# A change to a kernel

A Trainium2 kernel in raw Bass. Each change is traced through the code before it is run; then its result is given, and at the end why.

## The reference

~~~python
import numpy as np
import jax
import jax.numpy as jnp
def _softmax(x, axis=-1):
    return jax.nn.softmax(x, axis=axis)
def _gelu(x):
    return jax.nn.gelu(x, approximate=True)
def _silu(x):
    return jax.nn.silu(x)
def _sigmoid(x):
    return jax.nn.sigmoid(x)
def _layernorm(x, axis=-1, eps=1e-05):
    m = jnp.mean(x, axis=axis, keepdims=True)
    v = jnp.var(x, axis=axis, keepdims=True)
    return (x - m) / jnp.sqrt(v + eps)
def _scatter_add(tgt, idx, src, axis=0):
    return tgt.at[idx].add(src)
def _segment_sum(src, seg, n):
    return jax.ops.segment_sum(src, seg, n)
kernel_name = 'mk_rec_standalone_d1_rec_r8_53cfa7'
def setup_inputs(seed: int=0):
    np.random.seed(seed)
    _w = jnp.asarray
    def _rec_inputs():
        import jax
        import jax.numpy as jnp
        _rk = jax.random.key(seed)
        r_x = -0.000392918 + 0.999932 * jax.random.normal(jax.random.fold_in(_rk, 1), (2048, 32, 64), jnp.float32)
        return r_x
    r_x = _rec_inputs()
    def _L0_rec_setup():
        import jax, jax.numpy as jnp
        import numpy as np
        BATCH = 1024
        NUM_FIELDS = 32
        EMBED_DIM = 64
        NUM_IX = NUM_FIELDS * (NUM_FIELDS - 1) // 2
        key = jax.random.key(seed)
        kx, kk = jax.random.split(key)
        x = jax.random.normal(kx, (BATCH, NUM_FIELDS, EMBED_DIM), dtype=jnp.float32)
        fan = EMBED_DIM + EMBED_DIM
        limit = float(np.sqrt(6.0 / fan))
        kernel = jax.random.uniform(kk, (EMBED_DIM, NUM_IX, EMBED_DIM), dtype=jnp.float32, minval=-limit, maxval=limit)
        return {'x': x, 'kernel': kernel}
    _L0_rec_all = _L0_rec_setup()
    _L0_rec_in = {k: v for k, v in _L0_rec_all.items() if k in ('kernel',)}
    del _L0_rec_all
    return {'r_x': r_x, 'L0_rec_kernel': _L0_rec_in['kernel']}
def reference(r_x, L0_rec_kernel):
    import jax
    import jax.numpy as jnp
    def _L0_rec_ref(x, kernel):
        import jax, jax.numpy as jnp
        import numpy as np
        BATCH = 1024
        NUM_FIELDS = 32
        EMBED_DIM = 64
        NUM_IX = NUM_FIELDS * (NUM_FIELDS - 1) // 2
        num_fields = x.shape[1]
        row, col = np.triu_indices(num_fields, k=1)
        p = x[:, row]
        q = x[:, col]
        out = jnp.einsum('bni,oni,bno->bn', p, kernel, q)
        return out
    y = _L0_rec_ref(r_x, L0_rec_kernel)
    return y
_drawn_inputs = setup_inputs
def setup_inputs(seed=0):
    import zlib
    import numpy as np
    out = dict(_drawn_inputs(seed))
    spreads = {}
    factors = {}
    for name, (base, spread) in spreads.items():
        noise = np.random.default_rng([zlib.crc32(name.encode()), seed]).standard_normal(out[name].shape)
        drawn = base * np.exp(spread * noise) if base else spread * noise
        out[name] = jnp.asarray(drawn.astype(out[name].dtype))
    for name, factor in factors.items():
        out[name] = (out[name] * factor).astype(out[name].dtype)
    return out
~~~

## The kernel

This version passes the check below.

~~~python
from contextlib import ExitStack
import concourse.bass as bass
from concourse import mybir
BATCH = 2048
FIELDS = 32
E = 64
PAIRS = FIELDS * (FIELDS - 1) // 2
NAT = 4
XT = (FIELDS - NAT) // 2
ROUNDS = XT // 2
SINGLE = XT - 1
TILES = 2 * SINGLE + 1
PLACES = SINGLE
CH = 512
CHUNKS = BATCH // CH
HB = BATCH // 2
BT = BATCH // 128
RW = NAT * E
PIECES = 4
PB = BT // PIECES
CORNER = NAT - 1
BLK = 4 * 128
KRING = 3
TBUF, PBUF = 3, 7
GROUP = SINGLE + 1
SUM_LAG = 2
ROW_LAG = 4
def steps(rows_after, tiles):
    out = []
    for t in tiles:
        out.append(("tile", t))
        out += [("row", r) for r, after in rows_after.items() if t in after]
    return out
EVEN_STEPS = steps({0: (0, 1, 3, 4), 1: (6, 7, 9, 10)}, range(0, SINGLE + 1))
ODD_STEPS = steps({2: (15, 16, 18, 19), 3: (21, 22, 23, 24)}, range(SINGLE + 1, TILES))
UNITS = []
for kind, n in EVEN_STEPS + ODD_STEPS:
    if kind == "tile":
        UNITS += [("tile", n, 0), ("tile", n, 1)]
    else:
        UNITS.append(("row", n, sum(u[:2] == ("row", n) for u in UNITS)))
NU = len(UNITS)
ROW_UNITS = [l for l, u in enumerate(UNITS) if u[0] == "row"]
CORNER_UNITS = CORNER * PIECES
T_OF = [l % TBUF for l in range(NU)]
if NU % TBUF == 1:
    T_OF[-1] = 1
P_OF = [l % PBUF for l in range(NU)]
SLOTS = [("row", 0), ("row", 0), 0, 1, 2, 3, 4, 5, ("row", 1), ("row", 1), 6, 7, 8, 9, 10, 11,
         12, SINGLE, SINGLE, 14, ("row", 2), ("row", 2), 15, 16, 17, 18, 19, 20,
         ("row", 3), ("row", 3), 21, 22, 23, 24, 25, 26]
BLOCKS = len(SLOTS) // 4
def slot_of(tile):
    return SLOTS.index(tile)
def last_unit_of_block(b):
    readers = SLOTS[4 * b:4 * b + 4]
    return max(l for l, u in enumerate(UNITS) if (u[:2] if u[0] == "row" else u[1]) in readers)
def last_unit_of_tile(tile):
    return UNITS.index(("tile", tile, 1))
def user_before(l, buffers):
    for back, units in ((0, range(l - 1, -1, -1)), (1, range(NU - 1, l, -1))):
        for m in units:
            if buffers[m] == buffers[l]:
                return back, m
def second_row(place, j):
    most = j if isinstance(j, int) else ROUNDS - 2
    return 0 if place + most < PLACES else (j + (place + 16 - PLACES)) // 16
def build(nc, x, xn, w, wc, out, out_rows):
    f32, f32r = mybir.dt.float32, mybir.dt.float32r
    ALU, ACT, AX = mybir.AluOpType, mybir.ActivationFunctionType, mybir.AxisListType
    ctx = ExitStack()
    with ctx:
        def sb(name, shape, dt=f32):
            return ctx.enter_context(nc.sbuf_tensor(name, shape, dt))
        def sem(name):
            return ctx.enter_context(nc.semaphore(name))
        xs = sb("xs", [128, XT + 2, BATCH])
        xnat = xs[:, XT:XT + 2, :].rearrange("p a b -> p (a b)").rearrange("p (t n) -> p t n", n=RW)
        stack = sb("stack", [128, 4 * BATCH], f32r)
        kraw = sb("kraw", [128, BLK])
        khi = sb("khi", [128, KRING, BLK], f32r)
        klo = sb("klo", [128, KRING, BLK], f32r)
        prod = sb("prod", [128, PBUF, HB])
        sums = sb("sums", [128, CH])
        row_sums = sb("row_sums", [128, 2, BT, 2, NAT])
        ones = sb("ones", [128, 64])
        tps = ctx.enter_context(nc.psum_tensor("tps", [128, TBUF, HB], f32))
        rps = ctx.enter_context(nc.psum_tensor("rps", [128, 2, CH], f32))
        first_x = list(range(ROUNDS - 1, XT))
        rest_x = list(range(ROUNDS - 2, -1, -1))
        corner_loaded = [sem("corner_a_half_loaded"), sem("corner_a_loaded"), sem("corner_b_loaded")]
        xnat_loaded = sem("xnat_loaded")
        x_loaded = {k: sem(f"x_loaded_{k}") for k in first_x}
        x_rest_loaded = sem("x_rest_loaded")
        kraw_loaded = sem("kraw_loaded")
        ones_zeroed = sem("ones_zeroed")
        ones_ready = sem("ones_ready")
        khi_ready = sem("khi_ready")
        klo_ready = sem("klo_ready")
        xtmp_ready = sem("xtmp_ready")
        xhi_ready = sem("xhi_ready")
        xlo_ready = sem("xlo_ready")
        t_ready = sem("t_ready")
        prod_ready = sem("prod_ready")
        tile_summed = sem("tile_summed")
        halves_added = sem("halves_added")
        row_sums_zeroed = sem("row_sums_zeroed")
        row_reduced = sem("row_reduced")
        sums_copied = sem("sums_copied")
        sums_stored = sem("sums_stored")
        rows_stored = [sem("even_rows_stored"), sem("odd_rows_stored")]
        def units_before(i):
            return NU * i + CORNER_UNITS
        def blocks_before(i):
            return BLOCKS * i + CORNER
        def halves_before(i):
            return 8 * i + 2 * CORNER
        def pieces_before(i):
            return 4 * PIECES * i + CORNER_UNITS
        def row_of(engine, i):
            return ROUNDS - 1 - i if isinstance(i, int) else engine.snap(i * -1 + (ROUNDS - 1))
        block = ctx.enter_context(nc.Block())
        @block.sync
        def _(sp):
            def load_corner(n):
                if n:
                    sp.wait_ge(klo_ready, n)
                for top in (0, E):
                    sp.dma_start(kraw[top:top + E, :RW], wc[n]).then_inc(kraw_loaded, 16)
            def load_block(i, b):
                sp.wait_ge(klo_ready, blocks_before(i) + b)
                for top in (0, E):
                    sp.dma_start(kraw[top:top + E, :], w[i, b]).then_inc(kraw_loaded, 16)
            def load_x(k):
                sp.dma_start(xs[:, k, :], x[k]).then_inc(x_loaded[k], 16)
            load_corner(0)
            sp.dma_start(xs[:, 0, :HB], x[XT, :, :HB]).then_inc(corner_loaded[0], 16)
            sp.dma_start(xs[:, 0, HB:], x[XT, :, HB:]).then_inc(corner_loaded[1], 16)
            load_corner(1)
            sp.dma_start(xs[0:E, 1, :], x[XT + 1, 0:E, :]).then_inc(corner_loaded[2], 16)
            load_corner(2)
            sp.dma_start(xnat, xn).then_inc(xnat_loaded, 16)
            for k in first_x[:2]:
                load_x(k)
            for b in range(BLOCKS):
                load_block(0, b)
                if b < 3:
                    for k in first_x[2 + 2 * b:4 + 2 * b]:
                        load_x(k)
                elif b < 6:
                    sp.wait_ge(xlo_ready, halves_before(0))
                    for k in rest_x[2 * (b - 3):2 * (b - 2)]:
                        sp.dma_start(xs[:, k, :], x[k]).then_inc(x_rest_loaded, 16)
            with sp.Fori(1, ROUNDS) as i:
                for b in range(BLOCKS):
                    load_block(i, b)
        @block.scalar
        def _(act):
            def split_half(k, odd, slot, h):
                src = slice(E * odd, E * odd + E)
                dst = slice(E * (1 - odd), E * (1 - odd) + E)
                at = slot * BATCH + h * HB
                source = xs[src, k, h * HB:(h + 1) * HB]
                nc.scalar.activation(stack[src, at:at + HB], source, ACT.Copy).then_inc(xtmp_ready, 1)
                nc.scalar.activation(stack[dst, at:at + HB], source, ACT.Copy).then_inc(xhi_ready, 1)
            def even_half(i, j, n, h, first):
                if h == 0:
                    if first:
                        act.wait_ge(t_ready, PIECES if n == 0 else CORNER_UNITS)
                        act.wait_ge(x_loaded[ROUNDS + i if n else j], 16)
                    else:
                        act.wait_ge(t_ready, units_before(i - 1) + last_unit_of_tile(SINGLE - 1 + n) + 1)
                split_half(ROUNDS + i if n else j, 0, n, h)
            def odd_half(i, j, n, h):
                if h == 0:
                    act.wait_ge(t_ready, units_before(i))
                split_half(ROUNDS + i if n else j, 1, 2 + n, h)
            def weights(i, b, back=0):
                n = b % KRING
                act.wait_ge(kraw_loaded, 32 * (blocks_before(i) + b + 1))
                if back == "corner":
                    act.wait_ge(t_ready, (b + 1) * PIECES)
                else:
                    act.wait_ge(t_ready, units_before(i - back) + last_unit_of_block((b - KRING) % BLOCKS) + 1)
                nc.scalar.activation(khi[:, n, :], kraw[:, :], ACT.Copy).then_inc(khi_ready, 1)
            def store_rows(i, odd):
                act.wait_ge(row_reduced, pieces_before(i) + 2 * PIECES * (odd + 1))
                act.dma_start(out_rows[i, odd], row_sums[:, odd]).then_inc(rows_stored[odd], 16)
            def store_sums(i, odd, first):
                act.wait_ge(tile_summed, TILES * i + (TILES if odd else GROUP))
                if not first or odd:
                    act.wait_ge(sums_stored, 16 * (2 * i + odd))
                nc.scalar.activation(sums[:, :], rps[:, odd, :], ACT.Copy).then_inc(sums_copied, 1)
                act.wait_ge(sums_copied, 2 * i + odd + 1)
                act.dma_start(out[2 * i + odd], sums[:, :]).then_inc(sums_stored, 16)
            def corner():
                for n in range(CORNER):
                    act.wait_ge(kraw_loaded, 32 * (n + 1))
                    nc.scalar.activation(khi[:, n, :RW], kraw[:, :RW], ACT.Copy).then_inc(khi_ready, 1)
                    for h in range(2):
                        act.wait_ge(corner_loaded[2 if n == 2 else max(n, h)], 16)
                        split_half(n // 2, n % 2, (0, 2, 1)[n], h)
            def even_part(i, j, first):
                weights(i, 2, "corner" if first else 1)
                odd_half(i, j, 0, 0)
                if not first:
                    store_sums(i - 1, 1, False)
                    store_rows(i - 1, 1)
                weights(i, 3)
                odd_half(i, j, 0, 1)
                weights(i, 4)
                odd_half(i, j, 1, 0)
                odd_half(i, j, 1, 1)
                weights(i, 5)
            def odd_part(i, following, j, last, first=False):
                weights(i, 6)
                if not last:
                    even_half(following, j, 0, 0, False)
                store_sums(i, 0, first)
                store_rows(i, 0)
                if not last:
                    even_half(following, j, 0, 1, False)
                weights(i, 7)
                if not last:
                    even_half(following, j, 1, 0, False)
                weights(i, 8)
                if not last:
                    even_half(following, j, 1, 1, False)
                    weights(following, 0, 1)
                    weights(following, 1, 1)
            corner()
            for h in range(2):
                even_half(0, ROUNDS - 1, 0, h, True)
                weights(0, h, "corner")
            for h in range(2):
                even_half(0, ROUNDS - 1, 1, h, True)
            act.wait_ge(row_reduced, CORNER_UNITS)
            for odd in range(2):
                act.dma_start(out_rows[ROUNDS, odd], row_sums[:, odd]).then_inc(rows_stored[odd], 16)
            even_part(0, ROUNDS - 1, True)
            act.wait_ge(x_rest_loaded, 16 * len(rest_x))
            odd_part(0, 1, ROUNDS - 2, False, True)
            even_part(1, ROUNDS - 2, False)
            with act.Fori(2, ROUNDS) as i:
                j = row_of(act, i)
                odd_part(i - 1, i, j, False)
                even_part(i, j, False)
            odd_part(ROUNDS - 1, ROUNDS, None, True)
            store_sums(ROUNDS - 1, 1, False)
            store_rows(ROUNDS - 1, 1)
            act.wait_ge(sums_stored, 16 * 2 * ROUNDS)
            for odd in range(2):
                act.wait_ge(rows_stored[odd], 16 * (ROUNDS + 1))
        @block.gpsimd
        def _(pool):
            nc.gpsimd.memset(row_sums[:, :, :, :, :], 0.0).then_inc(row_sums_zeroed, 1)
            nc.gpsimd.memset(ones[:, :], 0.0).then_inc(ones_zeroed, 1)
            pool.wait_ge(ones_zeroed, 1)
            nc.gpsimd.memset(ones[0:E, 32:33], 1.0).then_inc(ones_ready, 1)
            nc.gpsimd.memset(ones[E:2 * E, 33:34], 1.0).then_inc(ones_ready, 1)
            pool.wait_ge(ones_ready, 2)
            pool.wait_ge(row_sums_zeroed, 1)
            def low_half(k, odd, slot, h, nth):
                src = slice(E * odd, E * odd + E)
                at = slot * BATCH + h * HB
                pool.wait_ge(xtmp_ready, nth)
                nc.gpsimd.tensor_tensor(stack[src, at:at + HB], xs[src, k, h * HB:(h + 1) * HB],
                                        stack[src, at:at + HB].bitcast(f32), ALU.subtract).then_inc(xlo_ready, 1)
            def even_half(i, j, n, h):
                low_half(ROUNDS + i if n else j, 0, n, h, halves_before(i) + 2 * n + h + 1)
            def odd_half(i, j, n, h, blocks, pieces):
                pool.wait_ge(klo_ready, blocks)
                if not (isinstance(pieces, int) and pieces == 0):
                    pool.wait_ge(halves_added, 2 * pieces)
                low_half(ROUNDS + i if n else j, 1, 2 + n, h, halves_before(i) + 4 + 2 * n + h + 1)
                pool.wait_ge(xlo_ready, halves_before(i) + 4 + 2 * n + h + 1)
            def weights(i, b, cols=BLK, nth=None):
                n = b % KRING
                pool.wait_ge(khi_ready, blocks_before(i) + b + 1 if nth is None else nth)
                nc.gpsimd.tensor_tensor(klo[:, n, :cols], kraw[:, :cols], khi[:, n, :cols].bitcast(f32),
                                        ALU.subtract).then_inc(klo_ready, 1)
            def piece(i, n):
                l = ROW_UNITS[n]
                v = prod[:, P_OF[l], :].rearrange("p (n o) -> p n o", o=E)
                pool.wait_ge(prod_ready, units_before(i) + l + 1)
                for m, width in enumerate((E // 2, E // 4)):
                    if m:
                        pool.wait_ge(halves_added, 2 * (4 * PIECES * i + n) + 1)
                    nc.gpsimd.tensor_tensor(v[:, :, 0:width], v[:, :, 0:width], v[:, :, width:2 * width],
                                            ALU.add).then_inc(halves_added, 1)
            def even_part(i, j):
                blocks, pieces = blocks_before(i), 4 * PIECES * i
                weights(i, 2)
                piece(i, 0)
                piece(i, 1)
                odd_half(i, j, 0, 0, blocks + 3, pieces + 2)
                piece(i, 2)
                piece(i, 3)
                weights(i, 3)
                odd_half(i, j, 0, 1, blocks + 4, pieces + 4)
                piece(i, 4)
                weights(i, 4)
                piece(i, 5)
                odd_half(i, j, 1, 0, blocks + 5, pieces + 6)
                piece(i, 6)
                piece(i, 7)
                odd_half(i, j, 1, 1, blocks + 5, pieces + 8)
                weights(i, 5)
            def odd_part(i, following, j, last):
                weights(i, 6)
                if not last:
                    even_half(following, j, 0, 0)
                piece(i, 8)
                piece(i, 9)
                if not last:
                    even_half(following, j, 0, 1)
                piece(i, 10)
                weights(i, 7)
                piece(i, 11)
                if not last:
                    even_half(following, j, 1, 0)
                weights(i, 8)
                piece(i, 12)
                piece(i, 13)
                if not last:
                    even_half(following, j, 1, 1)
                    weights(following, 0)
                piece(i, 14)
                piece(i, 15)
                if not last:
                    weights(following, 1)
            for n in range(CORNER):
                weights(0, n, RW, n + 1)
            pool.wait_ge(xlo_ready, halves_before(0))
            even_half(0, ROUNDS - 1, 0, 0)
            weights(0, 0)
            even_half(0, ROUNDS - 1, 0, 1)
            weights(0, 1)
            even_half(0, ROUNDS - 1, 1, 0)
            even_half(0, ROUNDS - 1, 1, 1)
            even_part(0, ROUNDS - 1)
            with pool.Fori(1, ROUNDS) as i:
                j = row_of(pool, i)
                odd_part(i - 1, i, j, False)
                even_part(i, j)
            odd_part(ROUNDS - 1, ROUNDS, None, True)
        @block.tensor
        def _(pe):
            def x_parts(odd, place, j, c):
                at = 2 * odd * BATCH + c * CH + second_row(place, j) * BATCH
                return stack[:, at:at + CH] if isinstance(at, int) else stack[:, bass.ds(at, CH)]
            def tile_half(j, tile, h, buf):
                if tile == SINGLE:
                    terms = [(slot_of(tile), lambda c: stack[:, 2 * BATCH + c * CH:2 * BATCH + (c + 1) * CH]),
                             (slot_of(tile) + 1, lambda c: stack[:, BATCH + c * CH:BATCH + (c + 1) * CH])]
                else:
                    odd = int(tile > SINGLE)
                    terms = [(slot_of(tile), lambda c: x_parts(odd, tile - (SINGLE + 1) * odd, j, c))]
                passes = [(part, slot, x_of) for slot, x_of in terms for part in (khi, klo)]
                for m, (part, slot, x_of) in enumerate(passes):
                    at = slot % 4 * 128
                    for c in range(2):
                        last = nc.tensor.matmul(tps[:, buf, c * CH:(c + 1) * CH],
                                                part[:, slot // 4 % KRING, at:at + 128], x_of(2 * h + c),
                                                start=m == 0, stop=m == len(passes) - 1)
                return last
            def row_piece(stack_slot, ring, piece, buf, skip=0):
                for t in range(PB):
                    first = stack_slot * BATCH + (piece * PB + t) * 128
                    for part in (khi, klo):
                        last = nc.tensor.matmul(tps[:, buf, t * RW + skip * E:(t + 1) * RW],
                                                stack[:, first:first + 128], part[:, ring, skip * E:RW],
                                                start=part is khi, stop=part is klo)
                return last
            def unit(i, j, l, first):
                kind, n, h = UNITS[l]
                back, user = user_before(l, T_OF)
                pe.wait_ge(prod_ready, units_before(i) if first and back else units_before(i - back) + user + 1)
                slot = slot_of(n) if kind == "tile" else SLOTS.index(("row", n))
                if h == 0:
                    last_slot = slot + (n == SINGLE and kind == "tile")
                    pe.wait_ge(klo_ready, blocks_before(i) + last_slot // 4 + 1)
                half = h if kind == "tile" else h * 2 // PIECES
                need = None
                if kind == "row":
                    need = n
                elif n in (0, SINGLE, SINGLE + 1):
                    need = {0: 0, SINGLE: 2, SINGLE + 1: 2}[n]
                elif (n - (SINGLE + 1) * (n > SINGLE)) + ROUNDS - 1 >= PLACES:
                    need = 1 + 2 * (n > SINGLE)
                if need is not None:
                    pe.wait_ge(xhi_ready, halves_before(i) + 2 * need + half + 1)
                    pe.wait_ge(xlo_ready, halves_before(i) + 2 * need + half + 1)
                if kind == "tile":
                    last = tile_half(j, n, h, T_OF[l])
                else:
                    last = row_piece(n, slot // 4 % KRING, h, T_OF[l])
                last.then_inc(t_ready, 1)
            def sum_tile(i, tile, first):
                odd = int(tile > SINGLE)
                place = tile - GROUP * odd
                if place == 0 and not first:
                    pe.wait_ge(sums_copied, 2 * i - 1 + odd)
                l = last_unit_of_tile(tile)
                pe.wait_ge(prod_ready, units_before(i) + l + 1)
                for c in range(CHUNKS):
                    last = nc.tensor.matmul(rps[32 * c:32 * c + 32, odd, :],
                                            ones[:, 32 - 2 * place:64 - 2 * place],
                                            prod[:, P_OF[l - 1 + c // 2], c % 2 * CH:(c % 2 + 1) * CH],
                                            start=place == 0, stop=place == GROUP - 1 - odd)
                last.then_inc(tile_summed, 1)
            def sums_due(i, l, first):
                for tile in range(TILES):
                    second = tile
                    if last_unit_of_tile(second) + SUM_LAG == l:
                        sum_tile(i, tile, first)
            def round_(i, j, first):
                for l in range(NU):
                    unit(i, j, l, first)
                    if not first:
                        sums_due(i - 1, l + NU, False)
                    sums_due(i, l, first)
            for n in range(CORNER_UNITS):
                row, piece = n // PIECES, n % PIECES
                if n >= TBUF:
                    pe.wait_ge(prod_ready, n - TBUF + 1)
                pe.wait_ge(klo_ready, row + 1)
                pe.wait_ge(xhi_ready, 2 * row + piece * 2 // PIECES + 1)
                pe.wait_ge(xlo_ready, 2 * row + piece * 2 // PIECES + 1)
                row_piece((0, 2, 1)[row], row, piece, n % TBUF, row + 1).then_inc(t_ready, 1)
            pe.wait_ge(ones_ready, 2)
            round_(0, ROUNDS - 1, True)
            with pe.Fori(1, ROUNDS) as i:
                j = row_of(pe, i)
                round_(i, j, False)
            sum_tile(ROUNDS - 1, TILES - 1, False)
        @block.vector
        def _(dve):
            def reduce_row(buf, half, place, piece, terms, skip=0):
                v = prod[:, buf, :].rearrange("p (t c o) -> p t c o", c=NAT, o=E)[:, :, skip:, 0:terms]
                nc.vector.tensor_reduce(row_sums[:, half, piece * PB:(piece + 1) * PB, place, skip:], v,
                                        AX.X, ALU.add).then_inc(row_reduced, 1)
            def multiply_row(piece, tbuf, pbuf, skip=0):
                def of(a):
                    return a.rearrange("p (t n) -> p t n", n=RW)[:, :, skip * E:]
                nc.vector.tensor_tensor(of(prod[:, pbuf, :]), of(tps[:, tbuf, :]),
                                        xnat[:, piece * PB:(piece + 1) * PB, skip * E:],
                                        ALU.mult).then_inc(prod_ready, 1)
            def multiply_half(i, j, tile, h, tbuf, pbuf):
                b = slice(h * HB, (h + 1) * HB)
                if tile == SINGLE:
                    for rows, k in ((slice(0, E), j), (slice(E, 2 * E), ROUNDS + i)):
                        last = nc.vector.tensor_tensor(prod[rows, pbuf, :], tps[rows, tbuf, :],
                                                       xs[rows, k, b], ALU.mult)
                else:
                    place = tile if tile < SINGLE else tile - SINGLE - 1
                    second = second_row(place, j)
                    k = j + (place + 1) if isinstance(second, int) and not second else \
                        (j * (second * -1 + 1) + (place + 1)) % (XT + 2)
                    last = nc.vector.tensor_tensor(prod[:, pbuf, :], tps[:, tbuf, :], xs[:, k, b], ALU.mult)
                last.then_inc(prod_ready, 1)
            def unit(i, j, l, first):
                kind, n, h = UNITS[l]
                back, user = user_before(l, P_OF)
                if not (first and back):
                    if UNITS[user][0] == "tile":
                        dve.wait_ge(tile_summed, TILES * (i - back) + UNITS[user][1] + 1)
                    else:
                        dve.wait_ge(row_reduced, pieces_before(i - back) + ROW_UNITS.index(user) + 1)
                dve.wait_ge(t_ready, units_before(i) + l + 1)
                if kind == "tile":
                    multiply_half(i, j, n, h, T_OF[l], P_OF[l])
                else:
                    multiply_row(h, T_OF[l], P_OF[l])
            def reduce_due(i, l):
                due = l - ROW_LAG
                if due in ROW_UNITS:
                    _, row, piece = UNITS[due]
                    n = ROW_UNITS.index(due)
                    if n in (0, 2 * PIECES):
                        dve.wait_ge(rows_stored[row // 2], 16 * (i + 1))
                    dve.wait_ge(halves_added, 2 * (4 * PIECES * i + n + 1))
                    reduce_row(P_OF[due], row // 2, row % 2, piece, E // 4)
            def round_(i, j, first):
                for l in range(NU):
                    reduce_due(i, l)
                    if first and UNITS[l][0] == "tile" and UNITS[l][2] == 0 and UNITS[l][1] + 1 < len(first_x):
                        dve.wait_ge(x_loaded[first_x[UNITS[l][1] + 1]], 16)
                    unit(i, j, l, first)
            for n in range(CORNER):
                src = slice(E * (n % 2), E * (n % 2) + E)
                for h in range(2):
                    at = (0, 2, 1)[n] * BATCH + h * HB
                    dve.wait_ge(xtmp_ready, 2 * n + h + 1)
                    nc.vector.tensor_tensor(stack[src, at:at + HB], xs[src, n // 2, h * HB:(h + 1) * HB],
                                            stack[src, at:at + HB].bitcast(f32), ALU.subtract)\
                        .then_inc(xlo_ready, 1)
            dve.wait_ge(xnat_loaded, 16)
            dve.wait_ge(row_sums_zeroed, 1)
            for n in range(CORNER_UNITS + 1):
                if n < CORNER_UNITS:
                    if n >= PBUF:
                        dve.wait_ge(row_reduced, n - PBUF + 1)
                    dve.wait_ge(t_ready, n + 1)
                    multiply_row(n % PIECES, n % TBUF, n % PBUF, n // PIECES + 1)
                if n:
                    row, piece = (n - 1) // PIECES, (n - 1) % PIECES
                    dve.wait_ge(prod_ready, n)
                    reduce_row((n - 1) % PBUF, row // 2, row % 2, piece, E, row + 1)
            dve.wait_ge(row_reduced, CORNER_UNITS)
            dve.wait_ge(x_loaded[first_x[0]], 16)
            round_(0, ROUNDS - 1, True)
            dve.wait_ge(x_rest_loaded, 16 * len(rest_x))
            with dve.Fori(1, ROUNDS) as i:
                j = row_of(dve, i)
                round_(i, j, False)
def tiles_of_round(i):
    j = ROUNDS - 1 - i
    even = [(2 * j, k) for k in range(j + 1, XT)] + [(2 * (XT - 1 - j), k) for k in range(XT - j, XT)]
    return even, [(r + 1, k) for r, k in even]
def rows_of_round(i):
    j = ROUNDS - 1 - i
    return 2 * j, 2 * (XT - 1 - j), 2 * j + 1, 2 * (XT - 1 - j) + 1
def pair_number(r, c):
    return r * FIELDS - r * (r + 1) // 2 + c - r - 1
def kernel(r_x, L0_rec_kernel):
    import numpy as np
    import concourse.bacc as bacc
    from concourse.bass_utils import run_bass_kernel_spmd
    x = np.asarray(r_x)
    wk = np.asarray(L0_rec_kernel)
    xt = np.ascontiguousarray(x.transpose(1, 2, 0)).reshape(FIELDS // 2, 2 * E, BATCH)
    xn = np.ascontiguousarray(x[:, FIELDS - NAT:].reshape(BT, 128, RW).transpose(1, 0, 2))
    by_in = wk.transpose(2, 1, 0)
    by_out = wk.transpose(0, 1, 2)
    wt = np.zeros((ROUNDS, E, 4 * BLOCKS, 2, E), wk.dtype)
    wc = np.zeros((CORNER, E, NAT, E), wk.dtype)
    order = np.zeros((2 * ROUNDS, 16, 2), np.int64) - 1
    row_order = np.zeros((ROUNDS + 1, 2, 2, NAT), np.int64) - 1
    last_fields = range(FIELDS - NAT, FIELDS)
    for i in range(ROUNDS):
        j = ROUNDS - 1 - i
        for odd, tiles in enumerate(tiles_of_round(i)):
            for s, (r, k) in enumerate(tiles):
                for m in range(2):
                    n = pair_number(r, 2 * k + m)
                    wt[i, :, slot_of(s + (SINGLE + 1) * odd), m] = by_in[:, n]
                    order[2 * i + odd, s, m] = n
        top = pair_number(2 * j, 2 * j + 1)
        low = pair_number(2 * (XT - 1 - j), 2 * (XT - 1 - j) + 1)
        wt[i, :, slot_of(SINGLE), 0] = by_out[:, top]
        wt[i, :, slot_of(SINGLE) + 1, 1] = by_in[:, low]
        order[2 * i, SINGLE] = top, low
        for row, r in enumerate(rows_of_round(i)):
            for m, c in enumerate(last_fields):
                n = pair_number(r, c)
                wt[i, :, SLOTS.index(("row", row)) + m // 2, m % 2] = by_in[:, n]
                row_order[i, row // 2, row % 2, m] = n
    for row in range(CORNER):
        for m in range(row + 1, NAT):
            n = pair_number(FIELDS - NAT + row, FIELDS - NAT + m)
            wc[row, :, m] = by_in[:, n]
            row_order[ROUNDS, row // 2, row % 2, m] = n
    wt = np.ascontiguousarray(wt.reshape(ROUNDS, E, BLOCKS, BLK).transpose(0, 2, 1, 3))
    wc = wc.reshape(CORNER, E, RW)
    f32 = mybir.dt.float32
    nc = bacc.Bacc("TRN2", target_bir_lowering=False, num_devices=1)
    arrays = {"x_t": xt, "x_nat": xn, "w_t": wt, "w_corner": wc}
    args = [nc.dram_tensor(name, a.shape, f32, kind="ExternalInput").ap() for name, a in arrays.items()]
    args += [nc.dram_tensor("sums_t", (2 * ROUNDS, 128, CH), f32, kind="ExternalOutput").ap(),
             nc.dram_tensor("row_sums_t", (ROUNDS + 1, 2, 128, BT, 2, NAT), f32, kind="ExternalOutput").ap()]
    build(nc, *args)
    got = run_bass_kernel_spmd(nc, [arrays], core_ids=[0]).results[0]
    tiles = np.asarray(got["sums_t"]).reshape(2 * ROUNDS, CHUNKS, 32, CH).transpose(1, 3, 0, 2).reshape(BATCH, -1)
    rows = np.asarray(got["row_sums_t"]).transpose(3, 2, 0, 1, 4, 5).reshape(BATCH, -1)
    result = np.empty((BATCH, PAIRS), x.dtype)
    for source, where in ((tiles, order.reshape(-1)), (rows, row_order.reshape(-1))):
        result[:, where[where >= 0]] = source[:, where >= 0]
    return result
~~~

## The check

Each version is built for the chip and then run in the instruction-level simulator with its race detector on. The run must end, and the outputs must be finite and agree with the reference within bounds. A version can fail by a data race, a semaphore race, a deadlock, NaN or inf, wrong values, a read of memory that it has not written, or a refusal by the build. The simulator fills memory that was never written with NaN and refuses most reads of bytes that still belong to an earlier tile.

## Change 1, to the kernel above

~~~diff
--- before.py
+++ after.py
@@ -23,8 +23,8 @@
 KRING = 3
 TBUF, PBUF = 3, 7
 GROUP = SINGLE + 1
-SUM_LAG = 2
-ROW_LAG = 4
+SUM_LAG = 3
+ROW_LAG = 5
 def steps(rows_after, tiles):
     out = []
     for t in tiles:
~~~

### Trace

1. The diff has one hunk with two constants. `SUM_LAG` goes from 2 to 3: it sets when PE issues `sum_tile`, which reads `prod`, writes the `rps` banks and increments `tile_summed`. `ROW_LAG` goes from 4 to 5: it sets when DVE issues `reduce_row`, which reads `prod`, writes `row_sums` and increments `row_reduced`. No shape or operand changes.

2. Constants: XT=14, ROUNDS=7, SINGLE=13, TILES=27, GROUP=14. Running `steps` by hand: tile 0 takes units 0,1; row 0 pieces are units 2, 5, 10, 13; row 1 pieces are 18, 21, 26, 29; tile 13 is 34,35; tile 14 is 36,37; row 2 is 40, 43, 48, 51; row 3 is 56, 59, 62, 65. Tile 24 is 63,64, tile 25 is 66,67, tile 26 is 68,69. NU=70, so `T_OF[-1]` is 1, and 70 % 7 = 0.

3. Does the later sum starve a `prod` slot in the middle of a round? Take tile 5, units 14,15, in slots 0 and 1. Its sum follows PE unit 18, which waits for the previous user of its PSUM buffer, unit 15. DVE unit 21 reuses slot 0 and waits `tile_summed` for tile 5. PE unit 18 needs nothing from DVE beyond unit 15, so the sum is reached before DVE must have unit 21. The `dve.wait_ge(tile_summed, ...)` line also keeps the overwrite behind the read.

4. Do the sums cross the round boundary correctly? Tile 24 gives 64+3=67, in its own round. Tile 25 gives 67+3=70, which is l=0 of the next round through `sums_due(i - 1, l + NU, False)`. Tile 26 gives 72, which is l=2 of the next round. Tile 0 of the new round gives 1+3=4, so the count stays in tile order. DVE unit 3 of that round needs slot 3, last used by unit 66 (tile 25), and that sum comes after PE unit 0. Rounds 0 to 5 are covered.

5. What about round 6? No following round exists, and the line after the loop is only `sum_tile(ROUNDS - 1, TILES - 1, False)`, which is tile 26. Tile 25 of round 6 is issued nowhere. `tile_summed` ends at 27*7-1 = 188, while `store_sums(ROUNDS - 1, 1, False)` waits for 27*6+27 = 189. That is a certain hang, if the run gets this far.

6. Row lag in the middle of a round: row piece unit 2 is reduced before DVE unit 7, and its slot 2 is rewritten at unit 9, whose wait needs that reduction already issued. The reduction waits `halves_added`, which Pool raises after `prod_ready` for unit 2. Pool's other waits before `piece(i, 0)` and `piece(i, 1)` concern khi and earlier units. Nothing closes a cycle there.

7. Row lag at the end of a round: `due = l - ROW_LAG`, and l runs over `range(NU)`, at most 69. The largest due value is 64. The last row unit is 65, so `reduce_due` never sees it, and unlike the sums there is no carry into the next round. With the old lag, 69-4 = 65 just reached it.

8. Counts for round 0: the corner gives `row_reduced` 12; the round adds 15 instead of 16, so DVE leaves round 0 at 27. In round 1, unit 0 has slot 0 and previous user 63, unit 1 has previous user 64, both tile 24, whose sum is issued after PE unit 67 of round 0. Both pass. Unit 2 has slot 2, and `user_before(2, P_OF)` gives back=1, user 65, a row. The wait is `row_reduced >= pieces_before(0) + 15 + 1` = 28.

9. Can anything raise it to 28? Only `reduce_row` on DVE does. The next `reduce_due` that fires is at l=7 of round 1, behind this wait on the same queue. DVE therefore waits for itself. ACT's `store_rows(0, 1)` wants 12+16 = 28 as well and never passes. PE stops once its `prod_ready` waits run dry.

10. Could a race appear earlier, in round 0? `row_sums` is written by DVE later than before, and `store_rows(0, 0)` waits 12+8 = 20, after all even pieces. The `rps` bank for the even group is copied after `tile_summed` 14, and PE rewrites it at place 0 only after `sums_copied`. The stack and weight rings hang on `t_ready`, `klo_ready` and `halves_added`, none of which moved. Each later read still has its own wait before the slot's reuse.

11. Ranking: the DVE self-wait in round 1 at unit 2 is certain on every schedule and comes first; the missing tile 25 sum would hang the end as well. No race stands ahead of it. The forecast is a deadlock.

Verdict before the run: it deadlocks (chance of passing: 2 in 100).

### Result

The version deadlocked.

~~~text
DeadlockException: Deadlock detected!
simulate(): machine quiescent with 6 timeline(s) still parked — deadlock:
  Core 0: DVE waits for an instruction of its own.
  The program has branches, so an instruction said to be still to come may never run.
  Core 0: DVE is stuck at I-3382 (RegisterAlu, just before kernel.py:446): row_reduced (Sem126) is 27 and must be >= 28. DVE I-3443 (TensorReduce, kernel.py:441) would add 1, but comes 17 instructions after this wait, on the same engine; 14 more instructions would add to it.
  Core 0: PL is stuck at I-860 (TensorTensor, kernel.py:289): prod_ready (Sem122) is 84 and must be >= 85. DVE I-3354 (TensorTensor, kernel.py:460) adds 1 on each pass of its loop, and DVE is stuck in that loop at I-3382; 69 more instructions would add to it.
  Core 0: PE is stuck at I-1970 (EventSemaphore, just before kernel.py:371): prod_ready (Sem122) is 84 and must be >= 85. DVE I-3354 (TensorTensor, kernel.py:460) adds 1 on each pass of its loop, and DVE is stuck in that loop at I-3382; 69 more instructions would add to it.
  Core 0: ACT is stuck at I-311 (DMACopy, kernel.py:188): row_reduced (Sem126) is 27 and must be >= 28. DVE I-3443 (TensorReduce, kernel.py:441) would add 1, but comes 17 instructions after I-3382, where DVE is stuck; 14 more instructions would add to it.
  Core 0: SP is stuck at I-4175 (FusedRegOps, just before kernel.py:133): klo_ready (Sem117) is 15 and must be >= 16. PL I-684 (TensorTensor, kernel.py:280) adds 1 on each pass of its loop, and PL is stuck in that loop at I-860; 11 more instructions would add to it.
~~~

## Trying a fix

Steps 7 to 9 found the reported fault: `row_reduced` is 27, DVE needs 28, and unit 65's reduction was never issued in round 0. A repair must issue it after unit 69. Step 5's missing tile 25 sum in round 6 needs its own mend.

~~~diff
--- before.py
+++ after.py
@@ -434,5 +434,7 @@
                 j = row_of(pe, i)
                 round_(i, j, False)
-            sum_tile(ROUNDS - 1, TILES - 1, False)
+            for tile in range(TILES):
+                if last_unit_of_tile(tile) + SUM_LAG >= NU:
+                    sum_tile(ROUNDS - 1, tile, False)
         @block.vector
         def _(dve):
@@ -488,4 +490,6 @@
                         dve.wait_ge(x_loaded[first_x[UNITS[l][1] + 1]], 16)
                     unit(i, j, l, first)
+                for l in range(NU, NU + ROW_LAG):
+                    reduce_due(i, l)
             for n in range(CORNER):
                 src = slice(E * (n % 2), E * (n % 2) + E)
~~~

The drain reduces unit 65 at l=70, so each round adds 16 before unit 2 reuses its slot. Its wait needs only Pool's `piece(i, 15)`, which depends on nothing DVE issues later. The tail sums tiles 25 and 26 in order, so `tile_summed` reaches 189. The remaining risk is an ordering at the round boundary, but slot 3 of `prod` is reused behind tile 25's sum, which follows PE unit 0. A pass is likely. Chance of passing: 95 in 100.

The patched version passed the check.

The run confirms that round 1 gets past DVE unit 2 and that the last round's sums and rows complete; it was not run on a chip. The patch cures both faults and keeps both longer lags. The hunks were not run apart, so neither is proven alone. A carry, with `reduce_due` at l=0 of the next round, would also put the reduction before unit 0, and the last round would still need a drain. The reduction has to come after unit 69 only if the longer lag is kept: with `ROW_LAG` back at 4 it would be issued before unit 69.

## Why change 1 failed

A lagged operation that falls past the end of `range(NU)` must be carried into the next round or drained after the loop. The code gives the rule. Before the change nothing fell past the end for rows, since 65 + 4 = 69 is the last l, and for sums 67 + 2 = 69 left only tile 26 to the closing `sum_tile`. A chip would hang too: DVE's wait for 28 can be met only by its own later reductions, which stand behind that wait on the same queue, and the Trainium skill's page on debugging hangs names unsatisfiable semaphore waits as a usual cause (not run).

The trace in hindsight. The forecast was right. Step 7 decided it, with steps 8 and 9 carrying it to the exact wait. The result settles that DVE stops in round 1 at unit 2 and that no race was reported before it. The second fault, in step 5, was never reached by the run of the change. The patched version issues tile 25's sum after the loop as well, and it ran to the end.

To carry over. When a lag constant in a software-pipelined unrolled round changes, compute the last due index against the last unit of each kind. Then check that whatever falls past the round's end is carried into the next round, or drained after the loop, for every round including the final one.
